# Banded attention recast as pairs of 64-row matmuls on the two halves of the PE array, with new PSUM bank and semaphore assignments

A Trainium2 kernel in raw Bass for eight cores, reviewed for correctness before it was run.

## The reference

~~~python
import numpy as np
import jax
import jax.numpy as jnp
def _softmax(x, axis=-1):
    return jax.nn.softmax(x, axis=axis)
def _gelu(x):
    return jax.nn.gelu(x, approximate=True)
def _silu(x):
    return jax.nn.silu(x)
def _sigmoid(x):
    return jax.nn.sigmoid(x)
def _layernorm(x, axis=-1, eps=1e-5):
    m = jnp.mean(x, axis=axis, keepdims=True)
    v = jnp.var(x, axis=axis, keepdims=True)
    return (x - m) / jnp.sqrt(v + eps)
def _scatter_add(tgt, idx, src, axis=0):
    return tgt.at[idx].add(src)
def _segment_sum(src, seg, n):
    return jax.ops.segment_sum(src, seg, n)
kernel_name = 'mk_prb_d1_jaxref_1024_ac2e21'
def setup_inputs(seed: int = 0):
    np.random.seed(seed)
    _w = jnp.asarray
    def _L0_attn_setup():
        import math
        import jax, jax.numpy as jnp
        import numpy as np
        NUM_HEADS = 8
        ATTN_STD = np.array([1.0, 2.0, 4.0, 8.0, 1.0, 2.0, 4.0, 8.0], dtype=np.float32)
        ATTN_OFFSET = np.array([-1.0, -2.0, -4.0, -8.0, -1.0, -2.0, -4.0, -8.0], dtype=np.float32)
        def _gaussian_attn_weights(qlen, dtype):
            stds = jnp.asarray(ATTN_STD, dtype=dtype)[:, None, None]
            offs = jnp.asarray(ATTN_OFFSET, dtype=dtype)[:, None, None]
            q = jnp.arange(qlen, dtype=dtype)[None, :, None]
            k = jnp.arange(qlen, dtype=dtype)[None, None, :]
            dist = k - q - offs
            inv_norm = 1.0 / (stds * math.sqrt(2.0 * math.pi))
            return inv_norm * jnp.exp(-0.5 * (dist / stds) ** 2)
        key = jax.random.key(seed)
        k1, k2, k3 = jax.random.split(key, 3)
        B, L, D = (2, 2048, 1024)
        values = jax.random.normal(k1, (B, L, D), dtype=jnp.float32)
        input_weights = 0.02 * jax.random.normal(k2, (D, D), dtype=jnp.float32)
        output_weight = 0.02 * jax.random.normal(k3, (D, D), dtype=jnp.float32)
        return {'values': values, 'input_weights': input_weights, 'output_weight': output_weight}
    _L0_attn_in = _L0_attn_setup()
    def _L0_ffn_setup():
        import jax, jax.numpy as jnp
        import numpy as np
        B, S, D = (4, 2048, 1024)
        N_EXPERTS, EXPERT_SIZE = (16, 256)
        WIDTH = N_EXPERTS * EXPERT_SIZE
        key = jax.random.key(seed)
        k_x, k_w1, k_w2, k_g = jax.random.split(key, 4)
        x = jax.random.normal(k_x, (B, S, D), dtype=jnp.float32)
        w1 = jax.random.normal(k_w1, (D, WIDTH), dtype=jnp.float32) / np.sqrt(D).astype(np.float32)
        b1 = jnp.zeros((WIDTH,), dtype=jnp.float32)
        w2 = jax.random.normal(k_w2, (WIDTH, D), dtype=jnp.float32) / np.sqrt(WIDTH).astype(np.float32)
        b2 = jnp.zeros((D,), dtype=jnp.float32)
        return {'x': x, 'w1': w1, 'b1': b1, 'w2': w2, 'b2': b2}
    _L0_ffn_in = _L0_ffn_setup()
    _d = {
        "L0_attn_values": _L0_attn_in["values"],
        "L0_attn_input_weights": _L0_attn_in["input_weights"],
        "L0_attn_output_weight": _L0_attn_in["output_weight"],
        "L0_ffn_w1": _L0_ffn_in["w1"],
        "L0_ffn_b1": _L0_ffn_in["b1"],
        "L0_ffn_w2": _L0_ffn_in["w2"],
        "L0_ffn_b2": _L0_ffn_in["b2"],
    }
    _x0 = _d["L0_attn_values"]
    _d["L0_attn_values"] = jax.random.normal(jax.random.fold_in(jax.random.key(seed), 1), (4, 4096, 1024), dtype=_x0.dtype)
    del _x0
    return _d
def reference(L0_attn_values, L0_attn_input_weights, L0_attn_output_weight, L0_ffn_w1, L0_ffn_b1, L0_ffn_w2, L0_ffn_b2):
    def _L0_attn_ref(values, input_weights, output_weight):
        import math
        import jax, jax.numpy as jnp
        import numpy as np
        NUM_HEADS = 8
        ATTN_STD = np.array([1.0, 2.0, 4.0, 8.0, 1.0, 2.0, 4.0, 8.0], dtype=np.float32)
        ATTN_OFFSET = np.array([-1.0, -2.0, -4.0, -8.0, -1.0, -2.0, -4.0, -8.0], dtype=np.float32)
        def _gaussian_attn_weights(qlen, dtype):
            stds = jnp.asarray(ATTN_STD, dtype=dtype)[:, None, None]
            offs = jnp.asarray(ATTN_OFFSET, dtype=dtype)[:, None, None]
            q = jnp.arange(qlen, dtype=dtype)[None, :, None]
            k = jnp.arange(qlen, dtype=dtype)[None, None, :]
            dist = k - q - offs
            inv_norm = 1.0 / (stds * math.sqrt(2.0 * math.pi))
            return inv_norm * jnp.exp(-0.5 * (dist / stds) ** 2)
        B, L, D = values.shape
        H = NUM_HEADS
        pd = D // H
        v = values @ input_weights.T
        v = v.reshape(B, L, H, pd).transpose(0, 2, 1, 3)
        probs = _gaussian_attn_weights(L, values.dtype)
        attended = jnp.einsum('hqk,bhkd->bhqd', probs, v)
        attended = attended.transpose(0, 2, 1, 3).reshape(B, L, D)
        return attended @ output_weight.T
    def _L0_ffn_ref(x, w1, b1, w2, b2):
        import jax, jax.numpy as jnp
        import numpy as np
        B, S, D = (4, 2048, 1024)
        N_EXPERTS, EXPERT_SIZE = (16, 256)
        WIDTH = N_EXPERTS * EXPERT_SIZE
        h = jax.nn.relu(jnp.einsum('bsd,dw->bsw', x, w1) + b1)
        return jnp.einsum('bsw,wd->bsd', h, w2) + b2
    x = L0_attn_values
    xn = _layernorm(x, axis=-1)
    x = x + _L0_attn_ref(xn, L0_attn_input_weights, L0_attn_output_weight) + _L0_ffn_ref(xn, L0_ffn_w1, L0_ffn_b1, L0_ffn_w2, L0_ffn_b2)
    return x
~~~

## The kernel before

This version passed the check below.

~~~python
import math
import numpy as np
import concourse.bass as bass
import concourse.mybir as mybir
from concourse.bass_utils import run_bass_kernel_spmd
F32 = mybir.dt.float32
BF16 = mybir.dt.bfloat16
AF = mybir.ActivationFunctionType
ALU = mybir.AluOpType
B, S, D, WID, NH = 4, 4096, 1024, 4096, 8
EPS = 1e-5
OWN = 2048
NT = 17
TOK = NT * 128
NO = 16
STD = [1.0, 2.0, 4.0, 8.0]
OFF = [-1.0, -2.0, -4.0, -8.0]
REACH = [16, 30, 62, 124]
PCOL = [128 + 2 * r for r in REACH]
POFF = [sum(PCOL[:k]) for k in range(4)]
GW = PCOL[3]
BASE = 16512
ACC_AT = 0
XN_AT = ACC_AT + 16 * 4096
WIN_AT = XN_AT + 8 * TOK * 2
V_AT = WIN_AT + 16384
ATT_AT = V_AT + NT * 2048
WOUT_AT = ATT_AT + 32768
MISC_AT = WOUT_AT + 16384
NPIECE = 4
PW = WID // NPIECE
PB = PW // 128
VORDER = [(0, 0, 256), (1, 0, 256), (0, 256, 256), (1, 256, 256), (2, 0, 256), (2, 256, 256),
          (0, 512, 256), (1, 512, 256), (2, 512, 256), (3, 0, 256), (3, 256, 256), (3, 512, 256),
          (0, 768, 256), (1, 768, 256), (2, 768, 256), (3, 768, 256)]
XT = 9
NP = 5
NSLOT = 6
VORDER += [(t, gq * 512, 512) for t in range(4, NT) for gq in range(2)]
NF2 = 32 * NPIECE + 1
def out_group(g2):
    if g2 >= NF2 - 2:
        return NO - 1, 512 + 256 * (g2 - (NF2 - 2)), 256
    o, gq = divmod(g2 % 32, 2)
    return o, gq * 512, 512
ROOT_BEHIND = {16: 7, 17: 8, 19: 9, 20: 10, 21: 11, 22: 12, 23: 13, 25: 14, 26: 15, 27: 16}
def groups_of(t):
    return max(i for i, g in enumerate(VORDER) if g[0] <= t) + 1
def build_nc():
    nc = bass.Bass("TRN2", target_bir_lowering=False)
    xp = nc.dram_tensor("xp", [TOK, D], F32, kind="ExternalInput").ap()
    w1 = nc.dram_tensor("w1", [D, WID], F32, kind="ExternalInput").ap()
    w2 = nc.dram_tensor("w2", [WID, D], F32, kind="ExternalInput").ap()
    wint = nc.dram_tensor("wint", [4, 2, 128, 1024], F32, kind="ExternalInput").ap()
    woutt = nc.dram_tensor("woutt", [D, D], F32, kind="ExternalInput").ap()
    small = nc.dram_tensor("small", [128, 36], F32, kind="ExternalInput").ap()
    b2t = nc.dram_tensor("b2t", [128, D], F32, kind="ExternalInput").ap()
    out = nc.dram_tensor("out", [OWN, D], F32, kind="ExternalOutput").ap()
    def at(name, cols, dt, off):
        return nc.alloc_sbuf_tensor_at(name, [128, cols], dt, offset=BASE + off).ap()
    acc = [at(f"acc{i}", 1024, F32, ACC_AT + i * 4096) for i in range(NO)]
    xn = at("xn", 8 * TOK, BF16, XN_AT)
    win_sb = at("win_sb", 8192, BF16, WIN_AT)
    vt = at("vt", NT * 1024, BF16, V_AT)
    att = at("att", 8 * OWN, BF16, ATT_AT)
    wout_sb = at("wout_sb", 8192, BF16, WOUT_AT)
    xntm = [at(f"xntm{i}", 1024, BF16, ATT_AT + (0, 2048, 4096, 6144, 28672, 30720)[i]) for i in range(NSLOT)]
    g0 = at("g0", GW, F32, ATT_AT + 8192)
    psq = [at(f"psq{k}", PCOL[k], F32, ATT_AT + 12288 + k * 1536) for k in range(4)]
    xh = at("xh", 1024, F32, ATT_AT + 24576)
    w1p = [at(f"w1p{i}", 8 * PW, BF16, (WIN_AT, V_AT + 16384)[i]) for i in range(2)]
    w2p = [at(f"w2p{i}", PB * 1024, BF16, (V_AT, ATT_AT + 16384)[i]) for i in range(2)]
    hid = [at(f"hid{i}", PB * 512, BF16, ATT_AT + i * 8192) for i in range(2)]
    b2_sb = at("b2_sb", 1024, F32, MISC_AT)
    prob = at("prob", sum(PCOL), BF16, MISC_AT + 4096)
    id_sb = at("id_sb", 128, BF16, MISC_AT + 6144)
    small_sb = at("small_sb", 36, F32, MISC_AT + 6400)
    one_sb = at("one_sb", 1, F32, MISC_AT + 7680)
    eps_sb = at("eps_sb", 1, F32, MISC_AT + 7744)
    lninv = at("lninv", 4, F32, MISC_AT + 7776)
    pre_sb = at("pre_sb", 1, F32, MISC_AT + 7712)
    st6 = [at(f"st6{i}", 12, F32, MISC_AT + 6592 + i * 64) for i in range(2)]
    mv = at("mv", 2 * NT, F32, MISC_AT + 6720)
    ve = at("ve", NT, F32, MISC_AT + 6880)
    rs = at("rs", NT, F32, MISC_AT + 6976)
    nw = at("nw", NT, F32, MISC_AT + 7072)
    i0 = at("i0", 128, F32, MISC_AT + 7168)
    def xin(t):
        return acc[t] if t < NO else xh
    pb = [nc.alloc_psum_tensor(f"pb{i}", [128, 512], F32).ap() for i in range(8)]
    ptr = [pb[6 + i].bitcast(BF16) for i in range(2)]
    sem = nc.alloc_semaphore
    s_x = [sem(f"s_x{i}") for i in range(NT)]
    s_i0, s_id, s_one, s_small, s_b2 = sem("s_i0"), sem("s_id"), sem("s_one"), sem("s_small"), sem("s_b2")
    s_win = [sem(f"s_win{i}") for i in range(4)]
    s_wout = sem("s_wout")
    s_w1 = [sem(f"s_w1{i}") for i in range(2)]
    s_w2 = [sem(f"s_w2{i}") for i in range(2)]
    s_iota, s_prob, s_step = sem("s_iota"), sem("s_prob"), sem("s_step")
    s_var, s_r0, s_root, s_xn = sem("s_var"), sem("s_r0"), sem("s_root"), sem("s_xn")
    s_xt, s_xfm = sem("s_xt"), sem("s_xfm")
    s_xd = [sem(f"s_xd{t}") for t in range(XT, NT)]
    s_vmm, s_vev = sem("s_vmm"), sem("s_vev")
    s_amm, s_ata, s_atd = sem("s_amm"), sem("s_ata"), sem("s_atd")
    s_omm, s_xb, s_y = sem("s_omm"), sem("s_xb"), sem("s_y")
    s_f1, s_relu, s_f2, s_fin = sem("s_f1"), sem("s_relu"), sem("s_f2"), sem("s_fin")
    s_o = sem("s_o")
    with nc.Block() as block:
        @block.sync
        def _(sync):
            sync.dma_start(xin(0)[:, :], xp[0:128, :]).then_inc(s_x[0], 16)
            sync.wait_ge(s_x[6], 16)
            sync.dma_start(small_sb[:, :], small[:, :]).then_inc(s_small, 16)
            sync.wait_ge(s_x[NT - 1], 16)
            for t in range(XT, NT):
                sync.wait_ge(s_xn, t + 1)
                sync.dma_start_transpose(
                    xn.rearrange("p (c n) -> p c n", c=8)[:, :, t * 128:(t + 1) * 128],
                    xntm[t % NSLOT][:, :]).then_inc(s_xd[t - XT], 16)
            sync.wait_ge(s_wout, 16)
            sync.dma_start(b2_sb[:, :], b2t[:, :]).then_inc(s_b2, 16)
            for g2 in range(32 * (NPIECE - 1), NF2):
                o, col, n = out_group(g2)
                sync.wait_ge(s_fin, g2 + 1)
                sync.dma_start(out[o * 128:(o + 1) * 128, col:col + n],
                               acc[o][:, col:col + n]).then_inc(s_o, 16)
            sync.wait_ge(s_o, 16 * (NF2 - 32 * (NPIECE - 1)))
            sync.nop()
        @block.gpsimd
        def _(g):
            def load_x(t):
                g.dma_start(xin(t)[:, :], xp[t * 128:(t + 1) * 128, :]).then_inc(s_x[t], 16)
            def load_win(q):
                g.dma_start(win_sb.rearrange("p (q h n) -> p q h n", q=4, h=2)[:, q, :, :],
                            wint[q].rearrange("h p n -> p h n")).then_inc(s_win[q], 16)
            load_x(1)
            load_win(0)
            g.iota(i0[:, :], pattern=[[-1, 128]], base=0, channel_multiplier=1,
                   allow_small_or_imprecise_dtypes=True).then_inc(s_i0, 1)
            load_x(2)
            load_win(1)
            load_x(3)
            load_win(2)
            load_x(4)
            load_win(3)
            for t in range(5, NT):
                load_x(t)
            g.iota(g0[:, :], pattern=[[-1, GW]], base=REACH[3], channel_multiplier=1,
                   allow_small_or_imprecise_dtypes=True).then_inc(s_iota, 1)
            def root(t):
                r, q, ve1 = rs[:, t:t + 1], nw[:, t:t + 1], ve[:, t:t + 1]
                g.wait_ge(s_r0, t + 1)
                done = 4 * (t - NP)
                g.tensor_scalar(ve1, mv[:, 2 * t + 1:2 * t + 2], float(np.float32(EPS)), None,
                                op0=ALU.add).then_inc(s_step, 1)
                g.tensor_tensor(q, r, r, op=ALU.mult).then_inc(s_step, 1)
                g.wait_ge(s_step, done + 2)
                g.tensor_tensor(q, q, ve1, op=ALU.mult).then_inc(s_step, 1)
                g.wait_ge(s_step, done + 3)
                g.tensor_scalar(q, q, -0.5, 1.5, op0=ALU.mult, op1=ALU.add).then_inc(s_step, 1)
                g.wait_ge(s_step, done + 4)
                g.tensor_tensor(r, r, q, op=ALU.mult).then_inc(s_root, 1)
            for t in range(NP, NT):
                root(t)
            g.wait_ge(s_xd[NT - 1 - XT], 16)
            g.dma_start(wout_sb.rearrange("p (c n) -> p c n", c=8),
                        woutt.rearrange("(c p) n -> p c n", p=128)).then_inc(s_wout, 16)
            def load_w1(p):
                g.dma_start(
                    w1p[p % 2].rearrange("p (c n) -> p c n", c=8),
                    w1.rearrange("(c p) n -> p c n", p=128)[:, :, p * PW:(p + 1) * PW]
                ).then_inc(s_w1[p % 2], 16)
            def load_w2(p):
                g.dma_start(
                    w2p[p % 2].rearrange("p (c n) -> p c n", c=PB),
                    w2.rearrange("(c p) n -> p c n", p=128)[:, p * PB:(p + 1) * PB, :]
                ).then_inc(s_w2[p % 2], 16)
            g.wait_ge(s_amm, 24)
            load_w1(0)
            g.wait_ge(s_amm, 32)
            load_w2(0)
            g.wait_ge(s_b2, 16)
            for o in range(NO):
                g.wait_ge(s_y, 2 * (o + 1))
                g.tensor_tensor(acc[o][:, :], acc[o][:, :], b2_sb[:, :], op=ALU.add).then_inc(s_xb, 1)
            g.wait_ge(s_omm, 32)
            load_w1(1)
            load_w2(1)
            for p in range(2, NPIECE):
                g.wait_ge(s_f1, 4 * PB * (p - 1))
                load_w1(p)
                g.wait_ge(s_f2, 32 * (p - 1))
                load_w2(p)
        @block.tensor
        def _(pe):
            def transposes(t):
                pe.wait_ge(s_xn, t + 1)
                if t >= 2:
                    pe.wait_ge(s_xfm, t - 1)
                for dc in range(8):
                    mm = pe.transpose(ptr[t % 2][:, dc * 128:(dc + 1) * 128],
                                      xntm[t % NSLOT][:, dc * 128:(dc + 1) * 128], id_sb[:, :])
                mm.then_inc(s_xt, 1)
            def values(i):
                t, col, n = VORDER[i]
                q, nq = col // 256, n // 256
                if t < XT:
                    pe.wait_ge(s_xfm, t + 1)
                else:
                    pe.wait_ge(s_xd[t - XT], 16)
                if t == 0:
                    pe.wait_ge(s_win[q], 16)
                if i >= 4:
                    pe.wait_ge(s_vev, i - 3)
                for dc in range(8):
                    mm = pe.matmul(
                        pb[i % 4][:, 0:n],
                        xn[:, dc * TOK + t * 128:dc * TOK + (t + 1) * 128],
                        win_sb.rearrange("p (q c n) -> p q c n", q=4, c=8)[:, q:q + nq, dc, :],
                        start=(dc == 0), stop=(dc == 7))
                mm.then_inc(s_vmm, 1)
            def attend(c):
                pe.wait_ge(s_vev, groups_of(4 * c + 4))
                if c == 0:
                    pe.wait_ge(s_prob, 4)
                for h in range(NH):
                    a = 8 * c + h
                    k, r = h % 4, REACH[h % 4]
                    if a >= 4:
                        pe.wait_ge(s_ata if a % 2 == 0 else s_atd, a // 2 - 1)
                    tiles = [t for t in range(4 * c - 1, 4 * c + 5) if t >= 0]
                    for t in tiles:
                        left = 128 * t - r
                        lo, hi = max(512 * c, left), min(512 * c + 512, left + PCOL[k])
                        mm = pe.matmul(
                            pb[4 + a % 4][:, lo - 512 * c:hi - 512 * c],
                            vt[:, t * 1024 + h * 128:t * 1024 + (h + 1) * 128],
                            prob[:, POFF[k] + lo - left:POFF[k] + hi - left],
                            start=(t == tiles[0]), stop=(t == tiles[-1]), skip_group_check=True)
                    mm.then_inc(s_amm, 1)
            def project(c):
                pe.wait_ge(s_ata, 4 * (c + 1))
                pe.wait_ge(s_atd, 4 * (c + 1))
                if c == 0:
                    pe.wait_ge(s_wout, 16)
                    pe.wait_ge(s_vev, len(VORDER))
                for og in range(8 * c, 8 * c + 8):
                    o, gq = divmod(og, 2)
                    if og >= 4:
                        pe.wait_ge(s_y, og - 3)
                    for h in range(NH):
                        mm = pe.matmul(
                            pb[og % 4][:, :],
                            att[:, h * OWN + o * 128:h * OWN + (o + 1) * 128],
                            wout_sb[:, h * 1024 + gq * 512:h * 1024 + (gq + 1) * 512],
                            start=(h == 0), stop=(h == 7))
                    mm.then_inc(s_omm, 1)
            def widen(p, c):
                for b in range(PB):
                    g1 = (4 * p + c) * PB + b
                    if g1 == 0:
                        pe.wait_ge(s_ata, 16)
                        pe.wait_ge(s_atd, 16)
                    if g1 >= 4:
                        pe.wait_ge(s_relu, g1 - 3)
                    if c == 0 and b == 0:
                        pe.wait_ge(s_w1[p % 2], 16 * (p // 2 + 1))
                    for dc in range(8):
                        col = dc * PW + b * 128
                        mm = pe.matmul(
                            pb[4 + g1 % 4][:, :], w1p[p % 2][:, col:col + 128],
                            xn[:, dc * TOK + c * 512:dc * TOK + (c + 1) * 512],
                            start=(dc == 0), stop=(dc == 7))
                    mm.then_inc(s_f1, 1)
            def narrow(p, c):
                i = 4 * p + c
                pe.wait_ge(s_relu, PB * (i + 1))
                if c == 0:
                    pe.wait_ge(s_w2[p % 2], 16 * (p // 2 + 1))
                for g2 in range(8 * i, NF2 if i == 4 * NPIECE - 1 else 8 * i + 8):
                    o, col, n = out_group(g2)
                    tt = o % 4
                    if g2 == 0:
                        pe.wait_ge(s_y, 32)
                    if g2 >= 4:
                        pe.wait_ge(s_fin, g2 - 3)
                    for b in range(PB):
                        mm = pe.matmul(
                            pb[g2 % 4][:, 0:n],
                            hid[i % 2][:, b * 512 + tt * 128:b * 512 + (tt + 1) * 128],
                            w2p[p % 2][:, b * 1024 + col:b * 1024 + col + n],
                            start=(b == 0), stop=(b == PB - 1))
                    mm.then_inc(s_f2, 1)
            def warm(n):
                for _ in range(n):
                    pe.matmul(pb[5][:, 0:128], id_sb[:, :], id_sb[:, :], start=True, stop=True)
            pe.wait_ge(s_id, 1)
            warm(44)
            transposes(0)
            warm(36)
            values(0)
            transposes(1)
            warm(14)
            values(1)
            warm(14)
            values(2)
            transposes(2)
            for i in range(3, 7):
                values(i)
            transposes(3)
            for i in range(7, 12):
                values(i)
            transposes(4)
            for i in range(12, 16):
                values(i)
            for t in range(4, NT):
                values(2 * t + 8)
                if t + 1 < XT:
                    transposes(t + 1)
                values(2 * t + 9)
            attend(0)
            attend(1)
            attend(2)
            project(0)
            attend(3)
            project(1)
            project(2)
            project(3)
            widen(0, 0)
            for i in range(4 * NPIECE):
                if i + 1 < 4 * NPIECE:
                    widen(*divmod(i + 1, 4))
                narrow(*divmod(i, 4))
        @block.vector
        def _(v):
            def stats(t):
                v.wait_ge(s_x[t], 16)
                v.bn_stats(st6[t % 2][:, 0:6], xin(t)[:, 0:512])
                v.bn_stats(st6[t % 2][:, 6:12], xin(t)[:, 512:1024])
                v.drain()
                if t >= NP:
                    v.bn_aggr(mv[:, 2 * t:2 * t + 2], st6[t % 2][:, :]).then_inc(s_var, 1)
                    return
                v.bn_aggr(mv[:, 2 * t:2 * t + 2], st6[t % 2][:, :])
                v.drain()
                v.tensor_scalar(ve[:, t:t + 1], mv[:, 2 * t + 1:2 * t + 2], float(np.float32(EPS)),
                                None, op0=ALU.add).then_inc(s_var, 1)
            def normalise(t):
                r, q = rs[:, t:t + 1], nw[:, t:t + 1]
                if t >= NP:
                    v.wait_ge(s_root, t - NP + 1)
                else:
                    v.wait_ge(s_r0, t + 1)
                    v.scalar_tensor_tensor(q, r, ve[:, t:t + 1], r, op0=ALU.mult, op1=ALU.mult)
                    v.drain()
                    v.tensor_scalar(q, q, -0.5, 1.5, op0=ALU.mult, op1=ALU.add)
                    v.drain()
                    v.tensor_mul(r, r, q)
                    v.drain()
                if NSLOT <= t < XT + NSLOT:
                    v.wait_ge(s_xt, t - NSLOT + 1)
                elif t >= XT + NSLOT:
                    v.wait_ge(s_xd[t - NSLOT - XT], 16)
                v.tensor_scalar(xntm[t % NSLOT][:, :], xin(t)[:, :], mv[:, 2 * t:2 * t + 1], r,
                                op0=ALU.subtract, op1=ALU.mult).then_inc(s_xn, 1)
            def att_odd(c):
                for a in range(8 * c + 1, 8 * c + 8, 2):
                    v.wait_ge(s_amm, a + 1)
                    col = (a % 8) * OWN + c * 512
                    v.tensor_copy(att[:, col:col + 512], pb[4 + a % 4][:, :]).then_inc(s_atd, 1)
            def residual(c):
                for og in range(8 * c, 8 * c + 8):
                    o, gq = divmod(og, 2)
                    dst = acc[o][:, gq * 512:(gq + 1) * 512]
                    v.wait_ge(s_omm, og + 1)
                    v.tensor_tensor(dst, pb[og % 4][:, :], dst, op=ALU.add).then_inc(s_y, 1)
            v.memset(eps_sb[:, :], float(np.float32(EPS)))
            for k in range(4):
                v.memset(lninv[:, k:k + 1], -math.log(STD[k] * math.sqrt(2.0 * math.pi)))
            v.memset(one_sb[:, :], 1.0).then_inc(s_one, 1)
            v.wait_ge(s_i0, 1)
            v.tensor_scalar(id_sb[:, :], i0[:, :], 0.0, None, op0=ALU.is_equal).then_inc(s_id, 1)
            for t in range(5):
                stats(t)
                normalise(t)
            stats(5)
            for t in range(5, NT):
                if t + 1 < NT:
                    stats(t + 1)
                normalise(t)
            att_odd(0)
            att_odd(1)
            att_odd(2)
            residual(0)
            att_odd(3)
            residual(1)
            residual(2)
            residual(3)
            for g2 in range(NF2):
                o, col, n = out_group(g2)
                dst = acc[o][:, col:col + n]
                if g2 < 32 and col == 0:
                    v.wait_ge(s_xb, o + 1)
                v.wait_ge(s_f2, g2 + 1)
                v.tensor_tensor(dst, pb[g2 % 4][:, 0:n], dst, op=ALU.add).then_inc(s_fin, 1)
        @block.scalar
        def _(sc):
            def rstd(t):
                r = rs[:, t:t + 1]
                sc.wait_ge(s_var, t + 1)
                if t >= NP:
                    sc.activation(r, mv[:, 2 * t + 1:2 * t + 2], AF.Ln, bias=eps_sb[:, 0:1])
                else:
                    sc.activation(r, ve[:, t:t + 1], AF.Ln)
                sc.drain()
                sc.activation(r, r, AF.Exp, scale=-0.5).then_inc(s_r0, 1)
            def xn_out(t):
                sc.wait_ge(s_xt, t + 1)
                sc.copy(xn.rearrange("p (c n) -> p c n", c=8)[:, :, t * 128:(t + 1) * 128],
                        ptr[t % 2][:, :].rearrange("p (c n) -> p c n", c=8)).then_inc(s_xfm, 1)
            def value_out(i):
                t, col, n = VORDER[i]
                sc.wait_ge(s_vmm, i + 1)
                sc.copy(vt[:, t * 1024 + col:t * 1024 + col + n], pb[i % 4][:, 0:n]).then_inc(s_vev, 1)
            def kernel_row(k):
                lo = REACH[3] - REACH[k]
                if k == 0:
                    sc.wait_ge(s_iota, 1)
                    sc.wait_ge(s_small, 16)
                sc.activation(psq[k][:, :], g0[:, lo:lo + PCOL[k]], AF.Square,
                              bias=one_sb[:, 0:1], scale=small_sb[:, 32 + k:33 + k])
                sc.drain()
                sc.activation(prob[:, POFF[k]:POFF[k] + PCOL[k]], psq[k][:, :], AF.Exp,
                              bias=lninv[:, k:k + 1], scale=-0.5).then_inc(s_prob, 1)
            def att_even(c):
                for a in range(8 * c, 8 * c + 8, 2):
                    sc.wait_ge(s_amm, a + 1)
                    col = (a % 8) * OWN + c * 512
                    sc.copy(att[:, col:col + 512], pb[4 + a % 4][:, :]).then_inc(s_ata, 1)
            sc.wait_ge(s_one, 1)
            sc.activation(pre_sb[:, :], one_sb[:, :], AF.Ln)
            rstd(0)
            xn_out(0)
            rstd(1)
            value_out(0)
            xn_out(1)
            rstd(2)
            value_out(1)
            value_out(2)
            xn_out(2)
            value_out(3)
            rstd(3)
            for i in range(4, 7):
                value_out(i)
            xn_out(3)
            value_out(7)
            rstd(4)
            for i in range(8, 12):
                value_out(i)
            xn_out(4)
            rstd(5)
            value_out(12)
            value_out(13)
            rstd(6)
            value_out(14)
            value_out(15)
            for t in range(4, NT):
                value_out(2 * t + 8)
                if t + 1 < XT:
                    xn_out(t + 1)
                if 2 * t + 8 in ROOT_BEHIND:
                    rstd(ROOT_BEHIND[2 * t + 8])
                value_out(2 * t + 9)
                if 2 * t + 9 in ROOT_BEHIND:
                    rstd(ROOT_BEHIND[2 * t + 9])
                if 10 <= t < 14:
                    kernel_row(t - 10)
            for c in range(4):
                att_even(c)
            sc.wait_ge(s_small, 16)
            for g1 in range(4 * NPIECE * PB):
                i, b = divmod(g1, PB)
                blk = (i // 4) * PB + b
                sc.wait_ge(s_f1, g1 + 1)
                sc.activation(hid[i % 2][:, b * 512:(b + 1) * 512], pb[4 + g1 % 4][:, :], AF.Relu,
                              bias=small_sb[:, blk:blk + 1]).then_inc(s_relu, 1)
    return nc
_NC_CACHE = None
def kernel(L0_attn_values, L0_attn_input_weights, L0_attn_output_weight,
           L0_ffn_w1, L0_ffn_b1, L0_ffn_w2, L0_ffn_b2):
    global _NC_CACHE
    x = np.asarray(L0_attn_values, dtype=np.float32)
    wint = np.asarray(L0_attn_input_weights, dtype=np.float32).T.reshape(2, 4, 128, 4, 256)
    wint = np.ascontiguousarray(wint.transpose(3, 0, 2, 1, 4)).reshape(4, 2, 128, 1024)
    woutt = np.ascontiguousarray(np.asarray(L0_attn_output_weight, dtype=np.float32).T)
    w1 = np.ascontiguousarray(np.asarray(L0_ffn_w1, dtype=np.float32))
    w2 = np.ascontiguousarray(np.asarray(L0_ffn_w2, dtype=np.float32))
    b1 = np.asarray(L0_ffn_b1, dtype=np.float32)
    b2 = np.asarray(L0_ffn_b2, dtype=np.float32)
    b2t = np.ascontiguousarray(np.broadcast_to(b2[None, :], (128, D)))
    if _NC_CACHE is None:
        _NC_CACHE = build_nc()
    nc = _NC_CACHE
    in_maps = []
    for c in range(8):
        b = c // 2
        if c % 2 == 0:
            xp = np.ascontiguousarray(x[b, :TOK])
            sgn = 1.0
        else:
            xp = np.ascontiguousarray(x[b, S - TOK:][::-1])
            sgn = -1.0
        small = np.empty((128, 36), dtype=np.float32)
        small[:, :32] = b1.reshape(32, 128).T
        small[:, 32:] = [sgn / std for std in STD]
        in_maps.append(dict(xp=xp, w1=w1, w2=w2, wint=wint, woutt=woutt,
                            small=small, b2t=b2t))
    res = run_bass_kernel_spmd(nc, in_maps, core_ids=list(range(8)))
    outp = np.empty((B, S, D), dtype=np.float32)
    for c in range(8):
        b = c // 2
        o = res.results[c]["out"]
        if c % 2 == 0:
            outp[b, :OWN] = o
        else:
            outp[b, OWN:] = o[::-1]
    return outp
~~~

## The change

The banded attention product is cut into 64-token blocks. Even blocks sit on partitions 0–63 and odd blocks on 64–127, so two K=64 matmuls for two different heads can run side by side in the PE array. Each group of four heads takes four phases: two open the banks with one half of each head, and two swap halves and finish the sums. Narrower blocks also stream fewer columns for the same reach. Groups alternate between PSUM banks 4–7 and 0–3, all projections follow all attention, and the FFN banks are swapped to match.

~~~diff
--- before.py
+++ after.py
@@ -1,5 +1,6 @@
 import math
+from itertools import zip_longest
 import numpy as np
 import concourse.bass as bass
 import concourse.mybir as mybir
 from concourse.bass_utils import run_bass_kernel_spmd
@@ -18,8 +19,10 @@
 REACH = [16, 30, 62, 124]
 PCOL = [128 + 2 * r for r in REACH]
 POFF = [sum(PCOL[:k]) for k in range(4)]
 GW = PCOL[3]
+HEADS = [((0, 4), (1, 5)), ((2, 6), (3, 7))]
+BANK_OF = {0: 0, 4: 1, 1: 2, 5: 3, 2: 0, 6: 1, 3: 2, 7: 3}
 BASE = 16512
 ACC_AT = 0
 XN_AT = ACC_AT + 16 * 4096
 WIN_AT = XN_AT + 8 * TOK * 2
@@ -100,9 +103,10 @@
     s_var, s_r0, s_root, s_xn = sem("s_var"), sem("s_r0"), sem("s_root"), sem("s_xn")
     s_xt, s_xfm = sem("s_xt"), sem("s_xfm")
     s_xd = [sem(f"s_xd{t}") for t in range(XT, NT)]
     s_vmm, s_vev = sem("s_vmm"), sem("s_vev")
-    s_amm, s_ata, s_atd = sem("s_amm"), sem("s_ata"), sem("s_atd")
+    s_t0, s_t1 = sem("s_t0"), sem("s_t1")
+    s_ata, s_atd = sem("s_ata"), sem("s_atd")
     s_omm, s_xb, s_y = sem("s_omm"), sem("s_xb"), sem("s_y")
     s_f1, s_relu, s_f2, s_fin = sem("s_f1"), sem("s_relu"), sem("s_f2"), sem("s_fin")
     s_o = sem("s_o")
     with nc.Block() as block:
@@ -174,11 +178,12 @@
                 g.dma_start(
                     w2p[p % 2].rearrange("p (c n) -> p c n", c=PB),
                     w2.rearrange("(c p) n -> p c n", p=128)[:, p * PB:(p + 1) * PB, :]
                 ).then_inc(s_w2[p % 2], 16)
-            g.wait_ge(s_amm, 24)
+            g.wait_ge(s_t0, 32)
+            g.wait_ge(s_t1, 32)
             load_w1(0)
-            g.wait_ge(s_amm, 32)
+            g.wait_ge(s_omm, 8)
             load_w2(0)
             g.wait_ge(s_b2, 16)
             for o in range(NO):
                 g.wait_ge(s_y, 2 * (o + 1))
@@ -218,30 +223,56 @@
                         xn[:, dc * TOK + t * 128:dc * TOK + (t + 1) * 128],
                         win_sb.rearrange("p (q c n) -> p q c n", q=4, c=8)[:, q:q + nq, dc, :],
                         start=(dc == 0), stop=(dc == 7))
                 mm.then_inc(s_vmm, 1)
-            def attend(c):
-                pe.wait_ge(s_vev, groups_of(4 * c + 4))
-                if c == 0:
+            def half_products(g, half, h, first, last):
+                c, k, r = g // 2, h % 4, REACH[h % 4]
+                bank = pb[(4, 0)[g % 2] + BANK_OF[h]]
+                blocks = [j for j in range(max(8 * c - 2, 0), 8 * c + 10)
+                          if j % 2 == half and 64 * j + 64 + r > 512 * c and 64 * j - r < 512 * c + 512]
+                for j in blocks:
+                    t, left, p = j // 2, 64 * j - r, 64 * half
+                    lo, hi = max(512 * c, left), min(512 * c + 512, left + 64 + 2 * r)
+                    off = POFF[k] + lo - (128 * t - r)
+                    yield pe.matmul(
+                        bank[:, lo - 512 * c:hi - 512 * c],
+                        vt[p:p + 64, t * 1024 + h * 128:t * 1024 + (h + 1) * 128],
+                        prob[p:p + 64, off:off + hi - lo],
+                        start=(first and j == blocks[0]), stop=(last and j == blocks[-1]),
+                        skip_group_check=True)
+            def phase(g, h0, h1, first):
+                a, b = half_products(g, 0, h0, first, not first), half_products(g, 1, h1, first, not first)
+                mm0 = mm1 = None
+                for x, y in zip_longest(a, b):
+                    mm0, mm1 = x or mm0, y or mm1
+                mm0.then_inc(s_t0, 1)
+                mm1.then_inc(s_t1, 1)
+            def attend(g):
+                c = g // 2
+                if g % 2 == 0:
+                    pe.wait_ge(s_vev, groups_of(4 * c + 4))
+                if g == 0:
                     pe.wait_ge(s_prob, 4)
-                for h in range(NH):
-                    a = 8 * c + h
-                    k, r = h % 4, REACH[h % 4]
-                    if a >= 4:
-                        pe.wait_ge(s_ata if a % 2 == 0 else s_atd, a // 2 - 1)
-                    tiles = [t for t in range(4 * c - 1, 4 * c + 5) if t >= 0]
-                    for t in tiles:
-                        left = 128 * t - r
-                        lo, hi = max(512 * c, left), min(512 * c + 512, left + PCOL[k])
-                        mm = pe.matmul(
-                            pb[4 + a % 4][:, lo - 512 * c:hi - 512 * c],
-                            vt[:, t * 1024 + h * 128:t * 1024 + (h + 1) * 128],
-                            prob[:, POFF[k] + lo - left:POFF[k] + hi - left],
-                            start=(t == tiles[0]), stop=(t == tiles[-1]), skip_group_check=True)
-                    mm.then_inc(s_amm, 1)
+                if g == 1:
+                    pe.wait_ge(s_vev, len(VORDER))
+                (p, q), (u, w) = HEADS[g % 2]
+                if g >= 2:
+                    pe.wait_ge(s_ata, 2 * (g - 2) + 1)
+                    pe.wait_ge(s_atd, 2 * (g - 2) + 1)
+                phase(g, p, q, True)
+                if g >= 2:
+                    pe.wait_ge(s_ata, 2 * (g - 2) + 2)
+                    pe.wait_ge(s_atd, 2 * (g - 2) + 2)
+                phase(g, u, w, True)
+                pe.wait_ge(s_t0, 4 * g + 1)
+                pe.wait_ge(s_t1, 4 * g + 1)
+                phase(g, q, p, False)
+                pe.wait_ge(s_t0, 4 * g + 2)
+                pe.wait_ge(s_t1, 4 * g + 2)
+                phase(g, w, u, False)
             def project(c):
-                pe.wait_ge(s_ata, 4 * (c + 1))
-                pe.wait_ge(s_atd, 4 * (c + 1))
+                pe.wait_ge(s_ata, max(4 * (c + 1), 14))
+                pe.wait_ge(s_atd, max(4 * (c + 1), 14))
                 if c == 0:
                     pe.wait_ge(s_wout, 16)
                     pe.wait_ge(s_vev, len(VORDER))
                 for og in range(8 * c, 8 * c + 8):
@@ -249,9 +280,9 @@
                     if og >= 4:
                         pe.wait_ge(s_y, og - 3)
                     for h in range(NH):
                         mm = pe.matmul(
-                            pb[og % 4][:, :],
+                            pb[4 + og % 4][:, :],
                             att[:, h * OWN + o * 128:h * OWN + (o + 1) * 128],
                             wout_sb[:, h * 1024 + gq * 512:h * 1024 + (gq + 1) * 512],
                             start=(h == 0), stop=(h == 7))
                     mm.then_inc(s_omm, 1)
@@ -267,9 +298,9 @@
                         pe.wait_ge(s_w1[p % 2], 16 * (p // 2 + 1))
                     for dc in range(8):
                         col = dc * PW + b * 128
                         mm = pe.matmul(
-                            pb[4 + g1 % 4][:, :], w1p[p % 2][:, col:col + 128],
+                            pb[g1 % 4][:, :], w1p[p % 2][:, col:col + 128],
                             xn[:, dc * TOK + c * 512:dc * TOK + (c + 1) * 512],
                             start=(dc == 0), stop=(dc == 7))
                     mm.then_inc(s_f1, 1)
             def narrow(p, c):
@@ -285,9 +316,9 @@
                     if g2 >= 4:
                         pe.wait_ge(s_fin, g2 - 3)
                     for b in range(PB):
                         mm = pe.matmul(
-                            pb[g2 % 4][:, 0:n],
+                            pb[4 + g2 % 4][:, 0:n],
                             hid[i % 2][:, b * 512 + tt * 128:b * 512 + (tt + 1) * 128],
                             w2p[p % 2][:, b * 1024 + col:b * 1024 + col + n],
                             start=(b == 0), stop=(b == PB - 1))
                     mm.then_inc(s_f2, 1)
@@ -317,16 +348,12 @@
                 values(2 * t + 8)
                 if t + 1 < XT:
                     transposes(t + 1)
                 values(2 * t + 9)
-            attend(0)
-            attend(1)
-            attend(2)
-            project(0)
-            attend(3)
-            project(1)
-            project(2)
-            project(3)
+            for g in range(8):
+                attend(g)
+            for c in range(4):
+                project(c)
             widen(0, 0)
             for i in range(4 * NPIECE):
                 if i + 1 < 4 * NPIECE:
                     widen(*divmod(i + 1, 4))
@@ -362,19 +389,20 @@
                 elif t >= XT + NSLOT:
                     v.wait_ge(s_xd[t - NSLOT - XT], 16)
                 v.tensor_scalar(xntm[t % NSLOT][:, :], xin(t)[:, :], mv[:, 2 * t:2 * t + 1], r,
                                 op0=ALU.subtract, op1=ALU.mult).then_inc(s_xn, 1)
-            def att_odd(c):
-                for a in range(8 * c + 1, 8 * c + 8, 2):
-                    v.wait_ge(s_amm, a + 1)
-                    col = (a % 8) * OWN + c * 512
-                    v.tensor_copy(att[:, col:col + 512], pb[4 + a % 4][:, :]).then_inc(s_atd, 1)
+            def att_second(g):
+                for i, (_, h) in enumerate(HEADS[g % 2]):
+                    v.wait_ge(s_t0, 4 * g + 3 + i)
+                    col = h * OWN + (g // 2) * 512
+                    v.tensor_copy(att[:, col:col + 512],
+                                  pb[(4, 0)[g % 2] + BANK_OF[h]][:, :]).then_inc(s_atd, 1)
             def residual(c):
                 for og in range(8 * c, 8 * c + 8):
                     o, gq = divmod(og, 2)
                     dst = acc[o][:, gq * 512:(gq + 1) * 512]
                     v.wait_ge(s_omm, og + 1)
-                    v.tensor_tensor(dst, pb[og % 4][:, :], dst, op=ALU.add).then_inc(s_y, 1)
+                    v.tensor_tensor(dst, pb[4 + og % 4][:, :], dst, op=ALU.add).then_inc(s_y, 1)
             v.memset(eps_sb[:, :], float(np.float32(EPS)))
             for k in range(4):
                 v.memset(lninv[:, k:k + 1], -math.log(STD[k] * math.sqrt(2.0 * math.pi)))
             v.memset(one_sb[:, :], 1.0).then_inc(s_one, 1)
@@ -387,23 +415,19 @@
             for t in range(5, NT):
                 if t + 1 < NT:
                     stats(t + 1)
                 normalise(t)
-            att_odd(0)
-            att_odd(1)
-            att_odd(2)
-            residual(0)
-            att_odd(3)
-            residual(1)
-            residual(2)
-            residual(3)
+            for g in range(8):
+                att_second(g)
+            for c in range(4):
+                residual(c)
             for g2 in range(NF2):
                 o, col, n = out_group(g2)
                 dst = acc[o][:, col:col + n]
                 if g2 < 32 and col == 0:
                     v.wait_ge(s_xb, o + 1)
                 v.wait_ge(s_f2, g2 + 1)
-                v.tensor_tensor(dst, pb[g2 % 4][:, 0:n], dst, op=ALU.add).then_inc(s_fin, 1)
+                v.tensor_tensor(dst, pb[4 + g2 % 4][:, 0:n], dst, op=ALU.add).then_inc(s_fin, 1)
         @block.scalar
         def _(sc):
             def rstd(t):
                 r = rs[:, t:t + 1]
@@ -431,13 +455,14 @@
                               bias=one_sb[:, 0:1], scale=small_sb[:, 32 + k:33 + k])
                 sc.drain()
                 sc.activation(prob[:, POFF[k]:POFF[k] + PCOL[k]], psq[k][:, :], AF.Exp,
                               bias=lninv[:, k:k + 1], scale=-0.5).then_inc(s_prob, 1)
-            def att_even(c):
-                for a in range(8 * c, 8 * c + 8, 2):
-                    sc.wait_ge(s_amm, a + 1)
-                    col = (a % 8) * OWN + c * 512
-                    sc.copy(att[:, col:col + 512], pb[4 + a % 4][:, :]).then_inc(s_ata, 1)
+            def att_first(g):
+                for i, (h, _) in enumerate(HEADS[g % 2]):
+                    sc.wait_ge(s_t1, 4 * g + 3 + i)
+                    col = h * OWN + (g // 2) * 512
+                    sc.copy(att[:, col:col + 512],
+                            pb[(4, 0)[g % 2] + BANK_OF[h]][:, :]).then_inc(s_ata, 1)
             sc.wait_ge(s_one, 1)
             sc.activation(pre_sb[:, :], one_sb[:, :], AF.Ln)
             rstd(0)
             xn_out(0)
@@ -474,16 +499,16 @@
                 if 2 * t + 9 in ROOT_BEHIND:
                     rstd(ROOT_BEHIND[2 * t + 9])
                 if 10 <= t < 14:
                     kernel_row(t - 10)
-            for c in range(4):
-                att_even(c)
+            for g in range(8):
+                att_first(g)
             sc.wait_ge(s_small, 16)
             for g1 in range(4 * NPIECE * PB):
                 i, b = divmod(g1, PB)
                 blk = (i // 4) * PB + b
                 sc.wait_ge(s_f1, g1 + 1)
-                sc.activation(hid[i % 2][:, b * 512:(b + 1) * 512], pb[4 + g1 % 4][:, :], AF.Relu,
+                sc.activation(hid[i % 2][:, b * 512:(b + 1) * 512], pb[g1 % 4][:, :], AF.Relu,
                               bias=small_sb[:, blk:blk + 1]).then_inc(s_relu, 1)
     return nc
 _NC_CACHE = None
 def kernel(L0_attn_values, L0_attn_input_weights, L0_attn_output_weight,
~~~

## The check

The check is the build for the chip, then a run in the instruction-level simulator with its race detector on. The run must end, and the outputs must be finite and agree with the reference within bounds. The ways it can end:

A. it passes
B. a data race: two accesses to the same memory (SBUF, PSUM or DRAM) that nothing orders, a PSUM bank conflict among them
C. a semaphore race: a wait that different increments can meet, or an increment or clear that is not ordered with a wait and can change what the wait sees
D. deadlock or hang: instructions wait on each other for ever, whether the build finds the cycle, the simulator stops, or the run times out
E. NaN or inf turns up in an output or on the way
F. wrong values: finite, but they differ from the reference by more than the check allows
G. a read of memory that was never written or still holds another tile's data, or an access out of bounds
H. the build refuses the kernel: no space, an operand or instruction that the hardware rules do not allow, or a check of the builder such as low-precision accumulation
I. the chip stops the program with an error

## The review, before the run

**Two row halves writing one bank.** The Trainium skill's PSUM page says that writes from different row tiles into one bank and quadrant collide unless software orders them.
- Within a phase, half 0 serves `h0` and half 1 serves `h1`, and `BANK_OF` gives them different banks.
- Phase 3 swaps the halves on p and q, behind `pe.wait_ge(s_t0, 4 * g + 1)` and the same wait on `s_t1`. Phase 4 waits for `4 * g + 2`.
- Each phase adds one to each semaphore, on the last matmul of its own half. `x or mm0` keeps that instruction when one generator is shorter.
- So 4g+1 is exactly phase 1 and 4g+2 exactly phase 2. The total is 32, which matches the gpsimd waits.

**Written bits.** `start` falls only on the first block of phase 1 or 2, and clears the whole bank. Later blocks overwrite clear columns and add to set ones, as in the old code. The even/odd union leaves no gap: for r=16, even blocks leave 32-column gaps that the 96-wide odd blocks cover.

**Indices.**
- For c>0 and r=124, block 8c-2 gives `off` = POFF+252 and width 60. It ends at 312, below 376.
- Block 8c-1 gives POFF+128+r and width r, ending exactly at PCOL.
- Block 8c+9 gives POFF+64 and width 60.
- The last block is 33, so t=16, the last V tile. No block list is empty and no width is below 16.
- Reach is still at least r on each side, at least about 14 standard deviations, so the dropped terms are negligible.

**Evacuation.**
- Head p finishes with half 1 in phase 3, and `att_first` waits for `s_t1` at 4g+3. Its half-0 part is covered because PE waited on `s_t0` before issuing phase 3.
- Head q finishes with half 0 in phase 3, and `att_second` waits for `s_t0` at 4g+3. Heads u and w use 4g+4.

**Bank reuse.**
- Group g waits for `2 * (g - 2) + 1` and then `+ 2` on both evacuation semaphores. Each engine adds two per group in the order (p, u) or (q, w), so the counts match.
- Group 0 takes banks 6 and 7 after the transposes. The earlier t=8 `values` calls already waited for `s_xfm` ≥ 9. The warm matmuls in bank 5 are long complete.
- Group 1 takes banks 0–3 after `pe.wait_ge(s_vev, len(VORDER))`.
- `project` takes banks 4–7 after `max(4 * (c + 1), 14)`. Fourteen covers groups 0–6, and group 6 is the last user of those banks. For c=3 the value is 16.
- `widen` takes banks 0–3 after 16 of each. `narrow` waits for `s_y` ≥ 32. Every reader (`residual`, Relu, the final add) was moved to the new bank numbers.

**SBUF overlays.**
- `att` covers `xntm`, `g0`, `psq` and `xh`. All `values` precede `attend`, so every `s_xd` has been met.
- Vector now writes head 4 over `psq[3]`, ordered by PE's `s_prob` ≥ 4 and then `s_t0`.
- Vector also writes head 6 over `xh`, which it finished reading in `normalise(16)`, upstream of the last transpose.
- `load_w1(0)` and `load_w2(0)` overwrite `win_sb` and `vt` only after both halves reach 32. The extra `s_omm` ≥ 8 wait is met by `project(0)`.

**Deadlock.** PE, scalar and vector all walk groups 0–7 in order, and PE and vector then the projections. `project` needs `s_y` from vector, which by then has only group 7 left, already issued on PE. The `wout` load is issued before gpsimd's new waits. No circle remains.

**Semaphore races.** `s_t0` and `s_t1` are incremented only by PE, each by one row half, and waits are monotone.

**Least trust.** Least certain is the half-array matmul itself: `vt[p:p + 64, ...]` against `prob[p:p + 64, ...]` at p=64 with no explicit tile position. The Trainium skill's TensorE page allows row starts of 0/32/64/96 and takes the row tile from the operands' start, which both operands share. The bank hand-over between halves is second, and its counts close.

Chances: A 0.83, B 0.05, C 0.01, D 0.02, E 0.01, F 0.03, G 0.01, H 0.03, I 0.01.
Forecast: A

## The result

The version passed the check. It also gave the right result on a Trainium2 chip.

## An earlier try

An earlier version of this change failed with a data race:

~~~text
PsumBankConflict: PSUM bank conflict (core 0): PE WRITE(pb4) and the earlier PE WRITE(pb4) both use PSUM bank 4, partitions 0-31, and nothing orders them: the earlier instruction is PE instruction #517 and engine PE is only synchronized with PE instructions through #484. PSUM collision: two Tensor Engine matmuls from different row tiles (stationary operands at SBUF partitions 0 and 64, tiling mode 64x128) write the same PSUM bank quadrant (partitions 0-127 and 0-127) without ordering. The PE array runs different row tiles of one tiling mode concurrently; on trn2 this is NRT error 1004 (PSUM_COLLISION) at 4 or more fp32 columns per matmul and silently wrong sums at 1-2 columns. Order the two with a semaphore wait, or put them on different banks. (neuron-cc's scheduler fences such pairs, in a pass concourse does not run; Tile serializes the accesses to each PSUM bank.)
Prior Instruction I-993 :  PE Matmult out=[dt.float32@pb4_set:[[512, 128], [1, 80]]] in=[dt.bfloat16@prob_83_set+16:[[976, 64], [1, 80]], dt.bfloat16@vt_61_set:[[17408, 64], [1, 128]]] start_tensor_calc=True stop_tensor_calc=False tile_size=(64, 128) tile_position=(0, 0) 
[cut]
~~~

From that version to this one:

~~~diff
--- before.py
+++ after.py
@@ -1,4 +1,5 @@
 import math
+from itertools import zip_longest
 import numpy as np
 import concourse.bass as bass
 import concourse.mybir as mybir
@@ -19,6 +20,8 @@
 PCOL = [128 + 2 * r for r in REACH]
 POFF = [sum(PCOL[:k]) for k in range(4)]
 GW = PCOL[3]
+HEADS = [((0, 4), (1, 5)), ((2, 6), (3, 7))]
+BANK_OF = {0: 0, 4: 1, 1: 2, 5: 3, 2: 0, 6: 1, 3: 2, 7: 3}
 BASE = 16512
 ACC_AT = 0
 XN_AT = ACC_AT + 16 * 4096
@@ -101,7 +104,8 @@
     s_xt, s_xfm = sem("s_xt"), sem("s_xfm")
     s_xd = [sem(f"s_xd{t}") for t in range(XT, NT)]
     s_vmm, s_vev = sem("s_vmm"), sem("s_vev")
-    s_amm, s_ata, s_atd = sem("s_amm"), sem("s_ata"), sem("s_atd")
+    s_t0, s_t1 = sem("s_t0"), sem("s_t1")
+    s_ata, s_atd = sem("s_ata"), sem("s_atd")
     s_omm, s_xb, s_y = sem("s_omm"), sem("s_xb"), sem("s_y")
     s_f1, s_relu, s_f2, s_fin = sem("s_f1"), sem("s_relu"), sem("s_f2"), sem("s_fin")
     s_o = sem("s_o")
@@ -175,9 +179,10 @@
                     w2p[p % 2].rearrange("p (c n) -> p c n", c=PB),
                     w2.rearrange("(c p) n -> p c n", p=128)[:, p * PB:(p + 1) * PB, :]
                 ).then_inc(s_w2[p % 2], 16)
-            g.wait_ge(s_amm, 24)
+            g.wait_ge(s_t0, 32)
+            g.wait_ge(s_t1, 32)
             load_w1(0)
-            g.wait_ge(s_amm, 32)
+            g.wait_ge(s_omm, 8)
             load_w2(0)
             g.wait_ge(s_b2, 16)
             for o in range(NO):
@@ -219,32 +224,54 @@
                         win_sb.rearrange("p (q c n) -> p q c n", q=4, c=8)[:, q:q + nq, dc, :],
                         start=(dc == 0), stop=(dc == 7))
                 mm.then_inc(s_vmm, 1)
-            def attend(c):
-                pe.wait_ge(s_vev, groups_of(4 * c + 4))
-                if c == 0:
+            def half_products(g, half, h, first, last):
+                c, k, r = g // 2, h % 4, REACH[h % 4]
+                bank = pb[(4, 0)[g % 2] + BANK_OF[h]]
+                blocks = [j for j in range(max(8 * c - 2, 0), 8 * c + 10)
+                          if j % 2 == half and 64 * j + 64 + r > 512 * c and 64 * j - r < 512 * c + 512]
+                for j in blocks:
+                    t, left, p = j // 2, 64 * j - r, 64 * half
+                    lo, hi = max(512 * c, left), min(512 * c + 512, left + 64 + 2 * r)
+                    off = POFF[k] + lo - (128 * t - r)
+                    yield pe.matmul(
+                        bank[:, lo - 512 * c:hi - 512 * c],
+                        vt[p:p + 64, t * 1024 + h * 128:t * 1024 + (h + 1) * 128],
+                        prob[p:p + 64, off:off + hi - lo],
+                        start=(first and j == blocks[0]), stop=(last and j == blocks[-1]),
+                        skip_group_check=True)
+            def phase(g, h0, h1, first):
+                a, b = half_products(g, 0, h0, first, not first), half_products(g, 1, h1, first, not first)
+                mm0 = mm1 = None
+                for x, y in zip_longest(a, b):
+                    mm0, mm1 = x or mm0, y or mm1
+                mm0.then_inc(s_t0, 1)
+                mm1.then_inc(s_t1, 1)
+            def attend(g):
+                c = g // 2
+                if g % 2 == 0:
+                    pe.wait_ge(s_vev, groups_of(4 * c + 4))
+                if g == 0:
                     pe.wait_ge(s_prob, 4)
-                for h in range(NH):
-                    a = 8 * c + h
-                    k, r = h % 4, REACH[h % 4]
-                    if a >= 4:
-                        pe.wait_ge(s_ata if a % 2 == 0 else s_atd, a // 2 - 1)
-                    tiles = [t for t in range(4 * c - 1, 4 * c + 5) if t >= 0]
-                    blocks = [j for j in range(8 * c - 2, 8 * c + 10) if j >= 0 and 64 * j + 64 + r > 512 * c and 64 * j - r < 512 * c + 512]
-                    for j in blocks:
-                        t, half = divmod(j, 2)
-                        left = 64 * j - r
-                        lo, hi = max(512 * c, left), min(512 * c + 512, left + 64 + 2 * r)
-                        off = POFF[k] + lo - (128 * t - r)
-                        p0 = 64 * half
-                        mm = pe.matmul(
-                            pb[4 + a % 4][:, lo - 512 * c:hi - 512 * c],
-                            vt[p0:p0 + 64, t * 1024 + h * 128:t * 1024 + (h + 1) * 128],
-                            prob[p0:p0 + 64, off:off + hi - lo],
-                            start=(j == blocks[0]), stop=(j == blocks[-1]), skip_group_check=True)
-                    mm.then_inc(s_amm, 1)
+                if g == 1:
+                    pe.wait_ge(s_vev, len(VORDER))
+                (p, q), (u, w) = HEADS[g % 2]
+                if g >= 2:
+                    pe.wait_ge(s_ata, 2 * (g - 2) + 1)
+                    pe.wait_ge(s_atd, 2 * (g - 2) + 1)
+                phase(g, p, q, True)
+                if g >= 2:
+                    pe.wait_ge(s_ata, 2 * (g - 2) + 2)
+                    pe.wait_ge(s_atd, 2 * (g - 2) + 2)
+                phase(g, u, w, True)
+                pe.wait_ge(s_t0, 4 * g + 1)
+                pe.wait_ge(s_t1, 4 * g + 1)
+                phase(g, q, p, False)
+                pe.wait_ge(s_t0, 4 * g + 2)
+                pe.wait_ge(s_t1, 4 * g + 2)
+                phase(g, w, u, False)
             def project(c):
-                pe.wait_ge(s_ata, 4 * (c + 1))
-                pe.wait_ge(s_atd, 4 * (c + 1))
+                pe.wait_ge(s_ata, max(4 * (c + 1), 14))
+                pe.wait_ge(s_atd, max(4 * (c + 1), 14))
                 if c == 0:
                     pe.wait_ge(s_wout, 16)
                     pe.wait_ge(s_vev, len(VORDER))
@@ -254,7 +281,7 @@
                         pe.wait_ge(s_y, og - 3)
                     for h in range(NH):
                         mm = pe.matmul(
-                            pb[og % 4][:, :],
+                            pb[4 + og % 4][:, :],
                             att[:, h * OWN + o * 128:h * OWN + (o + 1) * 128],
                             wout_sb[:, h * 1024 + gq * 512:h * 1024 + (gq + 1) * 512],
                             start=(h == 0), stop=(h == 7))
@@ -272,7 +299,7 @@
                     for dc in range(8):
                         col = dc * PW + b * 128
                         mm = pe.matmul(
-                            pb[4 + g1 % 4][:, :], w1p[p % 2][:, col:col + 128],
+                            pb[g1 % 4][:, :], w1p[p % 2][:, col:col + 128],
                             xn[:, dc * TOK + c * 512:dc * TOK + (c + 1) * 512],
                             start=(dc == 0), stop=(dc == 7))
                     mm.then_inc(s_f1, 1)
@@ -290,7 +317,7 @@
                         pe.wait_ge(s_fin, g2 - 3)
                     for b in range(PB):
                         mm = pe.matmul(
-                            pb[g2 % 4][:, 0:n],
+                            pb[4 + g2 % 4][:, 0:n],
                             hid[i % 2][:, b * 512 + tt * 128:b * 512 + (tt + 1) * 128],
                             w2p[p % 2][:, b * 1024 + col:b * 1024 + col + n],
                             start=(b == 0), stop=(b == PB - 1))
@@ -322,14 +349,10 @@
                 if t + 1 < XT:
                     transposes(t + 1)
                 values(2 * t + 9)
-            attend(0)
-            attend(1)
-            attend(2)
-            project(0)
-            attend(3)
-            project(1)
-            project(2)
-            project(3)
+            for g in range(8):
+                attend(g)
+            for c in range(4):
+                project(c)
             widen(0, 0)
             for i in range(4 * NPIECE):
                 if i + 1 < 4 * NPIECE:
@@ -367,17 +390,18 @@
                     v.wait_ge(s_xd[t - NSLOT - XT], 16)
                 v.tensor_scalar(xntm[t % NSLOT][:, :], xin(t)[:, :], mv[:, 2 * t:2 * t + 1], r,
                                 op0=ALU.subtract, op1=ALU.mult).then_inc(s_xn, 1)
-            def att_odd(c):
-                for a in range(8 * c + 1, 8 * c + 8, 2):
-                    v.wait_ge(s_amm, a + 1)
-                    col = (a % 8) * OWN + c * 512
-                    v.tensor_copy(att[:, col:col + 512], pb[4 + a % 4][:, :]).then_inc(s_atd, 1)
+            def att_second(g):
+                for i, (_, h) in enumerate(HEADS[g % 2]):
+                    v.wait_ge(s_t0, 4 * g + 3 + i)
+                    col = h * OWN + (g // 2) * 512
+                    v.tensor_copy(att[:, col:col + 512],
+                                  pb[(4, 0)[g % 2] + BANK_OF[h]][:, :]).then_inc(s_atd, 1)
             def residual(c):
                 for og in range(8 * c, 8 * c + 8):
                     o, gq = divmod(og, 2)
                     dst = acc[o][:, gq * 512:(gq + 1) * 512]
                     v.wait_ge(s_omm, og + 1)
-                    v.tensor_tensor(dst, pb[og % 4][:, :], dst, op=ALU.add).then_inc(s_y, 1)
+                    v.tensor_tensor(dst, pb[4 + og % 4][:, :], dst, op=ALU.add).then_inc(s_y, 1)
             v.memset(eps_sb[:, :], float(np.float32(EPS)))
             for k in range(4):
                 v.memset(lninv[:, k:k + 1], -math.log(STD[k] * math.sqrt(2.0 * math.pi)))
@@ -392,21 +416,17 @@
                 if t + 1 < NT:
                     stats(t + 1)
                 normalise(t)
-            att_odd(0)
-            att_odd(1)
-            att_odd(2)
-            residual(0)
-            att_odd(3)
-            residual(1)
-            residual(2)
-            residual(3)
+            for g in range(8):
+                att_second(g)
+            for c in range(4):
+                residual(c)
             for g2 in range(NF2):
                 o, col, n = out_group(g2)
                 dst = acc[o][:, col:col + n]
                 if g2 < 32 and col == 0:
                     v.wait_ge(s_xb, o + 1)
                 v.wait_ge(s_f2, g2 + 1)
-                v.tensor_tensor(dst, pb[g2 % 4][:, 0:n], dst, op=ALU.add).then_inc(s_fin, 1)
+                v.tensor_tensor(dst, pb[4 + g2 % 4][:, 0:n], dst, op=ALU.add).then_inc(s_fin, 1)
         @block.scalar
         def _(sc):
             def rstd(t):
@@ -436,11 +456,12 @@
                 sc.drain()
                 sc.activation(prob[:, POFF[k]:POFF[k] + PCOL[k]], psq[k][:, :], AF.Exp,
                               bias=lninv[:, k:k + 1], scale=-0.5).then_inc(s_prob, 1)
-            def att_even(c):
-                for a in range(8 * c, 8 * c + 8, 2):
-                    sc.wait_ge(s_amm, a + 1)
-                    col = (a % 8) * OWN + c * 512
-                    sc.copy(att[:, col:col + 512], pb[4 + a % 4][:, :]).then_inc(s_ata, 1)
+            def att_first(g):
+                for i, (h, _) in enumerate(HEADS[g % 2]):
+                    sc.wait_ge(s_t1, 4 * g + 3 + i)
+                    col = h * OWN + (g // 2) * 512
+                    sc.copy(att[:, col:col + 512],
+                            pb[(4, 0)[g % 2] + BANK_OF[h]][:, :]).then_inc(s_ata, 1)
             sc.wait_ge(s_one, 1)
             sc.activation(pre_sb[:, :], one_sb[:, :], AF.Ln)
             rstd(0)
@@ -479,14 +500,14 @@
                     rstd(ROOT_BEHIND[2 * t + 9])
                 if 10 <= t < 14:
                     kernel_row(t - 10)
-            for c in range(4):
-                att_even(c)
+            for g in range(8):
+                att_first(g)
             sc.wait_ge(s_small, 16)
             for g1 in range(4 * NPIECE * PB):
                 i, b = divmod(g1, PB)
                 blk = (i // 4) * PB + b
                 sc.wait_ge(s_f1, g1 + 1)
-                sc.activation(hid[i % 2][:, b * 512:(b + 1) * 512], pb[4 + g1 % 4][:, :], AF.Relu,
+                sc.activation(hid[i % 2][:, b * 512:(b + 1) * 512], pb[g1 % 4][:, :], AF.Relu,
                               bias=small_sb[:, blk:blk + 1]).then_inc(s_relu, 1)
     return nc
 _NC_CACHE = None
~~~

## Why

The riskiest place is two row halves of the PE array adding into one PSUM bank. The earlier try failed there. It ran even and odd blocks of one head back to back into `pb[4 + a % 4]`, and the detector reported row tiles at partitions 0 and 64 writing bank 4 with nothing ordering them.

The prior matmul in that report writes 80 columns of `pb4`, reads `prob` at +16 and reads `vt` at its start. That is c=0, h=0, j=0: `left` is -16, `hi` is 80 and `off` is 16. PE was "only synchronized with PE instructions through #484", so program order alone did not count.

This version separates the halves in space or in time:

- **Within a phase:** the halves serve different heads, and `BANK_OF` gives the two heads different banks.
- **Across phases:** when the halves swap, PE first runs `pe.wait_ge(s_t0, 4 * g + 1)` and the same wait on `s_t1`. Phase 4 waits for `4 * g + 2`. Each phase adds one to each semaphore, so those values name exactly phases 1 and 2.
- **Across groups:** groups g and g-2 share banks. `pe.wait_ge(s_ata, 2 * (g - 2) + 1)` and its partner on `s_atd` wait for the evacuation, which itself waited for the third or fourth phase of g-2.

`zip_longest` with `y or mm1` matters. For g=0, heads 0 and 4 have r=16: half 0 has five blocks (0, 2, 4, 6, 8) and half 1 has four, so the last pair has no `y` and `y or mm1` keeps block 7. Plain `zip` would still emit block 8, because it advances the first generator before the second one ends. The increment would then sit on block 6. Phase 3 could write head 0's bank, and vector could read head 4's, while block 8 is in flight (not run).

With these wait values, two semaphores matter as well. With one shared count and the same values, an increment from either half could satisfy a wait meant for the other (not run).

The accumulation holds because `start` is set only on the first block of each head's opening phase. It clears the written bits of the whole bank. For head 0 at c=0 the even blocks leave columns 80–111 untouched; block 1 covers 48–143, overwriting the clear columns and adding to the others. A second `start` in the closing phase would clear the bits again and lose the opening sums where the two overlap (not run).

`project` needs `max(4 * (c + 1), 14)`. After `attend(7)` PE has proved only 12 evacuations per engine, which is groups 0–5. Group 6 is the last user of banks 4–7, and 2 × 7 = 14 covers it. With the old count of 4, `project(0)` could overwrite group 6 before it was copied out (not run). `widen` waits for 16 on both before it takes banks 0–3, and `narrow` waits for `s_y` at 32 before it takes banks 4–7.

In SBUF, the heads changed engines: vector now writes head 4 over `psq[3]`, and scalar writes head 1 over `xntm`. PE's `s_prob`, `s_xfm` and `s_xd` waits come before the attention matmuls, so `s_t0` and `s_t1` carry that order onward.

The evidence does not settle which of these waits is the tightest, since no run of this version left a single one out. No timing is shown, so whether the halves overlap enough to save time is open.

## On a chip

The version also gave the right result on a Trainium2 chip, so agreement there is shown by that run. The Trainium skill's PSUM page describes collisions as depending on accesses that overlap in time, so one clean chip run samples the timing while the order itself rests on the waits in the code. Nothing shown gives the speed on the chip.

## The review in hindsight

The review was right. The step that decided it was the bank hand-over. It took the rule that different row tiles, here of one tiling mode, may not write one bank and quadrant unordered, saw that `BANK_OF` separates the halves within a phase, and matched `4 * g + 1` and `4 * g + 2` to phases 1 and 2. The earlier try failed at exactly that point, and the phases, the split of heads over banks and those waits are what was added there.

It also closed the uneven generators ("`x or mm0` keeps that instruction when one generator is shorter") and the 14 in `project`. It did not count out a case in which the lengths differ. Group 0 has five blocks in half 0 against four in half 1, so a guard is needed, and the one that acts there is `y or mm1`, not the `x or mm0` the review named.

Two smaller points stand. It put least trust in the 64-row matmul without an explicit tile position and ranked the hand-over second. The earlier tool text shows the builder forming `tile_size=(64, 128) tile_position=(0, 0)` by itself and the detector reporting tiling mode 64x128, so the hand-over was the more dangerous place.

It also said the warm matmuls in bank 5 "are long complete" without a line. `transposes(2)` comes after the last `warm`, and `pe.wait_ge(s_xfm, t + 1)` in the t=2 `values` waits for that transpose to be copied out.

## What to carry to other kernels

Where each row tile has its own count, check that the increment sits on that tile's last matmul even when the two streams differ in length. When banks change owner between stages, derive each wait from the last user of those banks, not only from the data the next stage reads.
